# Expert-result combination in the mixture-of-experts phase: accumulating DMAs for the first five groups of token tiles, Vector engine adds for the last three

A Trainium2 kernel in raw Bass, reviewed for correctness before it was run.

## The reference

~~~python
import numpy as np
import jax
import jax.numpy as jnp
def _softmax(x, axis=-1):
    return jax.nn.softmax(x, axis=axis)
def _gelu(x):
    return jax.nn.gelu(x, approximate=True)
def _silu(x):
    return jax.nn.silu(x)
def _sigmoid(x):
    return jax.nn.sigmoid(x)
def _layernorm(x, axis=-1, eps=1e-05):
    m = jnp.mean(x, axis=axis, keepdims=True)
    v = jnp.var(x, axis=axis, keepdims=True)
    return (x - m) / jnp.sqrt(v + eps)
def _scatter_add(tgt, idx, src, axis=0):
    return tgt.at[idx].add(src)
def _segment_sum(src, seg, n):
    return jax.ops.segment_sum(src, seg, n)
kernel_name = 'mk_hybrid_d1_jaxref_r4_aa5c6a'
def setup_inputs(seed: int=0):
    np.random.seed(seed)
    _w = jnp.asarray
    def _L0_attn_a_setup():
        import jax, jax.numpy as jnp
        import numpy as np
        B, S, D = (4, 1024, 256)
        CHUNK = 64
        MAX_LR = 0.2
        MIN_DECAY = 0.5
        MAX_NORM = 30.0
        NORM_EPS = 1e-05
        def _forward(x, M_init, eta_w, eta_b, alpha_w, alpha_b, gate_w, gate_b, vg_w1, vg_w2):
            b, s, d = x.shape
            n_ch = s // CHUNK
            def value_gen(y):
                h = jax.nn.silu(y @ vg_w1.T) @ vg_w2.T
                return h + y
            x_chunks = x.reshape(b, n_ch, CHUNK, d).transpose(1, 0, 2, 3)
            M0 = jnp.broadcast_to(M_init, (b, d, d))
            def step(M, chunk):
                eta_tok = jax.nn.sigmoid(chunk @ eta_w + eta_b[0]) * MAX_LR
                alpha_tok = MIN_DECAY + jax.nn.sigmoid(chunk @ alpha_w + alpha_b[0]) * (1.0 - MIN_DECAY)
                eta = eta_tok.mean(axis=1)[:, None, None]
                alpha = alpha_tok.mean(axis=1)[:, None, None]
                outputs = jnp.einsum('bci,boi->bco', chunk, M)
                nrm = jnp.sqrt(jnp.sum(chunk * chunk, axis=-1, keepdims=True))
                keys = chunk / jnp.maximum(nrm, NORM_EPS)
                k_mean = keys.mean(axis=1)
                v_target = value_gen(outputs).mean(axis=1)
                Mk = jnp.einsum('boi,bi->bo', M, k_mean)
                err = v_target - Mk
                update = err[:, :, None] * k_mean[:, None, :]
                M_new = alpha * M + eta * update
                gate = jax.nn.sigmoid(k_mean @ gate_w + gate_b[0])[:, None, None]
                M_new = gate * M_new + (1.0 - gate) * M
                M_norm = jnp.sqrt(jnp.sum(M_new * M_new, axis=(-2, -1), keepdims=True))
                scale = jnp.minimum(MAX_NORM / (M_norm + 1e-06), 1.0)
                return (M_new * scale, outputs)
            M_final, outs = jax.lax.scan(step, M0, x_chunks)
            outs = outs.transpose(1, 0, 2, 3).reshape(b, s, d)
            final_out = value_gen(outs)
            return (final_out, M_final)
        def _reference_tuple_inner(x, M_init, eta_w, eta_b, alpha_w, alpha_b, gate_w, gate_b, vg_w1, vg_w2):
            return _forward(x, M_init, eta_w, eta_b, alpha_w, alpha_b, gate_w, gate_b, vg_w1, vg_w2)
        key = jax.random.key(seed)
        ks = jax.random.split(key, 10)
        return {'x': jax.random.normal(ks[0], (B, S, D), jnp.float32), 'M_init': jax.random.normal(ks[1], (D, D), jnp.float32) * 0.02, 'eta_w': jax.random.normal(ks[2], (D,), jnp.float32) * 0.02, 'eta_b': jax.random.normal(ks[3], (1,), jnp.float32), 'alpha_w': jax.random.normal(ks[4], (D,), jnp.float32) * 0.02, 'alpha_b': jax.random.normal(ks[5], (1,), jnp.float32), 'gate_w': jax.random.normal(ks[6], (D,), jnp.float32) * 0.02, 'gate_b': jax.random.normal(ks[7], (1,), jnp.float32), 'vg_w1': jax.random.normal(ks[8], (D, D), jnp.float32) * 0.02, 'vg_w2': jax.random.normal(ks[9], (D, D), jnp.float32) * 0.02}
    _L0_attn_a_in = _L0_attn_a_setup()
    def _L0_attn_b_setup():
        import jax, jax.numpy as jnp
        import numpy as np
        B, N, D_MODEL, H = (4, 512, 256, 16)
        key = jax.random.key(seed)
        k1, k2, k3 = jax.random.split(key, 3)
        x = jax.random.normal(k1, (B, N, D_MODEL), dtype=jnp.float32)
        Wqkv = jax.random.normal(k2, (3 * D_MODEL, D_MODEL), dtype=jnp.float32) * 0.02
        bqkv = jnp.zeros((3 * D_MODEL,), dtype=jnp.float32)
        Wo = jax.random.normal(k3, (D_MODEL, D_MODEL), dtype=jnp.float32) * 0.02
        bo = jnp.zeros((D_MODEL,), dtype=jnp.float32)
        return {'x': x, 'Wqkv': Wqkv, 'bqkv': bqkv, 'Wo': Wo, 'bo': bo}
    _L0_attn_b_in = _L0_attn_b_setup()
    def _L0_ffn_setup():
        import jax, jax.numpy as jnp
        import numpy as np
        B, S, H = (2, 1024, 256)
        E, K, I = (8, 2, 352)
        key = jax.random.key(seed)
        ks = jax.random.split(key, 9)
        sc = 0.02
        return {'hidden_states': jax.random.normal(ks[0], (B, S, H), jnp.float32), 'gate_w': jax.random.normal(ks[1], (E, H), jnp.float32) * sc, 'w_gate': jax.random.normal(ks[2], (E, H, I), jnp.float32) * sc, 'w_up': jax.random.normal(ks[3], (E, H, I), jnp.float32) * sc, 'w_down': jax.random.normal(ks[4], (E, I, H), jnp.float32) * sc, 'sw_gate': jax.random.normal(ks[5], (H, I), jnp.float32) * sc, 'sw_up': jax.random.normal(ks[6], (H, I), jnp.float32) * sc, 'sw_down': jax.random.normal(ks[7], (I, H), jnp.float32) * sc, 'shared_gate_w': jax.random.normal(ks[8], (1, H), jnp.float32) * sc}
    _L0_ffn_in = _L0_ffn_setup()
    _d = {'L0_attn_a_x': _L0_attn_a_in['x'], 'L0_attn_a_M_init': _L0_attn_a_in['M_init'], 'L0_attn_a_eta_w': _L0_attn_a_in['eta_w'], 'L0_attn_a_eta_b': _L0_attn_a_in['eta_b'], 'L0_attn_a_alpha_w': _L0_attn_a_in['alpha_w'], 'L0_attn_a_alpha_b': _L0_attn_a_in['alpha_b'], 'L0_attn_a_gate_w': _L0_attn_a_in['gate_w'], 'L0_attn_a_gate_b': _L0_attn_a_in['gate_b'], 'L0_attn_a_vg_w1': _L0_attn_a_in['vg_w1'], 'L0_attn_a_vg_w2': _L0_attn_a_in['vg_w2'], 'L0_attn_b_Wqkv': _L0_attn_b_in['Wqkv'], 'L0_attn_b_bqkv': _L0_attn_b_in['bqkv'], 'L0_attn_b_Wo': _L0_attn_b_in['Wo'], 'L0_attn_b_bo': _L0_attn_b_in['bo'], 'L0_ffn_gate_w': _L0_ffn_in['gate_w'], 'L0_ffn_w_gate': _L0_ffn_in['w_gate'], 'L0_ffn_w_up': _L0_ffn_in['w_up'], 'L0_ffn_w_down': _L0_ffn_in['w_down'], 'L0_ffn_sw_gate': _L0_ffn_in['sw_gate'], 'L0_ffn_sw_up': _L0_ffn_in['sw_up'], 'L0_ffn_sw_down': _L0_ffn_in['sw_down'], 'L0_ffn_shared_gate_w': _L0_ffn_in['shared_gate_w']}
    _x0 = _d['L0_attn_a_x']
    _d['L0_attn_a_x'] = jax.random.normal(jax.random.fold_in(jax.random.key(seed), 1), (4, 1024, 256), dtype=_x0.dtype)
    del _x0
    return _d
def reference(L0_attn_a_x, L0_attn_a_M_init, L0_attn_a_eta_w, L0_attn_a_eta_b, L0_attn_a_alpha_w, L0_attn_a_alpha_b, L0_attn_a_gate_w, L0_attn_a_gate_b, L0_attn_a_vg_w1, L0_attn_a_vg_w2, L0_attn_b_Wqkv, L0_attn_b_bqkv, L0_attn_b_Wo, L0_attn_b_bo, L0_ffn_gate_w, L0_ffn_w_gate, L0_ffn_w_up, L0_ffn_w_down, L0_ffn_sw_gate, L0_ffn_sw_up, L0_ffn_sw_down, L0_ffn_shared_gate_w):
    def _L0_attn_a_ref(x, M_init, eta_w, eta_b, alpha_w, alpha_b, gate_w, gate_b, vg_w1, vg_w2):
        import jax, jax.numpy as jnp
        import numpy as np
        B, S, D = (4, 1024, 256)
        CHUNK = 64
        MAX_LR = 0.2
        MIN_DECAY = 0.5
        MAX_NORM = 30.0
        NORM_EPS = 1e-05
        def _forward(x, M_init, eta_w, eta_b, alpha_w, alpha_b, gate_w, gate_b, vg_w1, vg_w2):
            b, s, d = x.shape
            n_ch = s // CHUNK
            def value_gen(y):
                h = jax.nn.silu(y @ vg_w1.T) @ vg_w2.T
                return h + y
            x_chunks = x.reshape(b, n_ch, CHUNK, d).transpose(1, 0, 2, 3)
            M0 = jnp.broadcast_to(M_init, (b, d, d))
            def step(M, chunk):
                eta_tok = jax.nn.sigmoid(chunk @ eta_w + eta_b[0]) * MAX_LR
                alpha_tok = MIN_DECAY + jax.nn.sigmoid(chunk @ alpha_w + alpha_b[0]) * (1.0 - MIN_DECAY)
                eta = eta_tok.mean(axis=1)[:, None, None]
                alpha = alpha_tok.mean(axis=1)[:, None, None]
                outputs = jnp.einsum('bci,boi->bco', chunk, M)
                nrm = jnp.sqrt(jnp.sum(chunk * chunk, axis=-1, keepdims=True))
                keys = chunk / jnp.maximum(nrm, NORM_EPS)
                k_mean = keys.mean(axis=1)
                v_target = value_gen(outputs).mean(axis=1)
                Mk = jnp.einsum('boi,bi->bo', M, k_mean)
                err = v_target - Mk
                update = err[:, :, None] * k_mean[:, None, :]
                M_new = alpha * M + eta * update
                gate = jax.nn.sigmoid(k_mean @ gate_w + gate_b[0])[:, None, None]
                M_new = gate * M_new + (1.0 - gate) * M
                M_norm = jnp.sqrt(jnp.sum(M_new * M_new, axis=(-2, -1), keepdims=True))
                scale = jnp.minimum(MAX_NORM / (M_norm + 1e-06), 1.0)
                return (M_new * scale, outputs)
            M_final, outs = jax.lax.scan(step, M0, x_chunks)
            outs = outs.transpose(1, 0, 2, 3).reshape(b, s, d)
            final_out = value_gen(outs)
            return (final_out, M_final)
        def _reference_tuple_inner(x, M_init, eta_w, eta_b, alpha_w, alpha_b, gate_w, gate_b, vg_w1, vg_w2):
            return _forward(x, M_init, eta_w, eta_b, alpha_w, alpha_b, gate_w, gate_b, vg_w1, vg_w2)
        return _reference_tuple_inner(x, M_init, eta_w, eta_b, alpha_w, alpha_b, gate_w, gate_b, vg_w1, vg_w2)[0]
    def _L0_attn_b_ref(x, Wqkv, bqkv, Wo, bo):
        import jax, jax.numpy as jnp
        import numpy as np
        B, N, D_MODEL, H = (4, 512, 256, 16)
        b, n, _ = x.shape
        qkv = x @ Wqkv.T + bqkv
        qkv = qkv.reshape(b, n, H, -1).transpose(0, 2, 1, 3)
        q, k, v = jnp.split(qkv, 3, axis=-1)
        scale = k.shape[-1] ** 0.5
        scores = jnp.einsum('bhqd,bhkd->bhqk', q, k) / scale
        attn = jax.nn.softmax(scores, axis=-1)
        out = jnp.einsum('bhqk,bhkd->bhqd', attn, v)
        out = out.transpose(0, 2, 1, 3).reshape(b, n, -1)
        return out @ Wo.T + bo
    def _L0_ffn_ref(hidden_states, gate_w, w_gate, w_up, w_down, sw_gate, sw_up, sw_down, shared_gate_w):
        import jax, jax.numpy as jnp
        import numpy as np
        B, S, H = (2, 1024, 256)
        E, K, I = (8, 2, 352)
        b, s, h = hidden_states.shape
        x = hidden_states.reshape(-1, h)
        logits = jnp.einsum('th,eh->te', x, gate_w)
        probs = jax.nn.softmax(logits.astype(jnp.float32), axis=-1)
        topk_w, topk_i = jax.lax.top_k(probs, K)
        topk_w = topk_w / jnp.sum(topk_w, axis=-1, keepdims=True)
        combine = jnp.sum(jax.nn.one_hot(topk_i, E, dtype=topk_w.dtype) * topk_w[..., None], axis=1)
        combine = combine.astype(x.dtype)
        g = jnp.einsum('th,ehi->eti', x, w_gate)
        u = jnp.einsum('th,ehi->eti', x, w_up)
        eo = jnp.einsum('eti,eih->eth', jax.nn.silu(g) * u, w_down)
        out = jnp.einsum('te,eth->th', combine, eo)
        sg = jax.nn.sigmoid(jnp.einsum('th,oh->to', x, shared_gate_w))
        so = jax.nn.silu(x @ sw_gate) * (x @ sw_up) @ sw_down
        out = out + sg * so
        return out.reshape(b, s, h)
    x = L0_attn_a_x
    x = x + _L0_attn_a_ref(_layernorm(x, axis=-1), L0_attn_a_M_init, L0_attn_a_eta_w, L0_attn_a_eta_b, L0_attn_a_alpha_w, L0_attn_a_alpha_b, L0_attn_a_gate_w, L0_attn_a_gate_b, L0_attn_a_vg_w1, L0_attn_a_vg_w2)
    x = x + _L0_ffn_ref(_layernorm(x, axis=-1), L0_ffn_gate_w, L0_ffn_w_gate, L0_ffn_w_up, L0_ffn_w_down, L0_ffn_sw_gate, L0_ffn_sw_up, L0_ffn_sw_down, L0_ffn_shared_gate_w)
    x = x + _L0_attn_b_ref(_layernorm(x, axis=-1), L0_attn_b_Wqkv, L0_attn_b_bqkv, L0_attn_b_Wo, L0_attn_b_bo)
    x = x + _L0_ffn_ref(_layernorm(x, axis=-1), L0_ffn_gate_w, L0_ffn_w_gate, L0_ffn_w_up, L0_ffn_w_down, L0_ffn_sw_gate, L0_ffn_sw_up, L0_ffn_sw_down, L0_ffn_shared_gate_w)
    return x
_drawn_inputs = setup_inputs
def setup_inputs(seed=0):
    import zlib
    import numpy as np
    out = dict(_drawn_inputs(seed))
    spreads = {'L0_attn_b_bqkv': (0.0, 0.268), 'L0_attn_b_bo': (0.0, 0.1)}
    factors = {'L0_attn_a_eta_w': 200.0,
     'L0_attn_a_alpha_w': 79.035,
     'L0_attn_a_gate_w': 200.0,
     'L0_attn_a_vg_w1': 5.482,
     'L0_attn_a_vg_w2': 5.494,
     'L0_attn_b_Wqkv': 8.0,
     'L0_ffn_sw_gate': 2.964,
     'L0_ffn_sw_up': 2.937,
     'L0_ffn_sw_down': 2.933,
     'L0_ffn_shared_gate_w': 8.0}
    for name, (base, spread) in spreads.items():
        noise = np.random.default_rng([zlib.crc32(name.encode()), seed]).standard_normal(out[name].shape)
        drawn = base * np.exp(spread * noise) if base else spread * noise
        out[name] = jnp.asarray(drawn.astype(out[name].dtype))
    for name, factor in factors.items():
        out[name] = (out[name] * factor).astype(out[name].dtype)
    return out
~~~

## The kernel before

This version passed the check below.

Parts that the change does not touch are left out, as marked.

~~~python
import concourse.bass as bass
from concourse import mybir
from contextlib import ExitStack
F32 = mybir.dt.float32
I32 = mybir.dt.int32
U32 = mybir.dt.uint32
BF16 = mybir.dt.bfloat16
F32R = mybir.dt.float32r
ALU = mybir.AluOpType
ACT = mybir.ActivationFunctionType
AX = mybir.AxisListType
P = 128
B, S, D = 4, 1024, 256
TOKENS = B * S
NT = TOKENS // P
KD = D // P
E, TOPK, I = 8, 2, 352
SHARED = E
IP = -(-I // P) * P
KI = IP // P
NBT = (TOKENS * TOPK) // P + E
NB = NBT - 1
XW = D + 16
SRC = 6
AHEAD = 4
LOOK = 4
BESIDE = (TOKENS // P - LOOK) // LOOK
NA = LOOK + 17
PIECE = 8
GU = 2 * I
RC = E + 2
NS = NT + NB
EPS = 1e-5
def new_semaphore(nc, sems, name):
    sems.append(nc.alloc_semaphore(name))
# ... lines 36 to 41 left out
        nc.tensor.matmul(bank[:, :].rearrange("p (r t) -> p r t", t=P), ones[:, :], ones[:, None, :].to_broadcast([P, 4, P]),
                         start=True, stop=True)
def ffn_phase(nc, tag, X, stats, ident, ones, work, W, weights_loaded, xn_d, ys, out=None):
    ctx = ExitStack()
    sems = []
    ctx.callback(release, nc, sems)
    with ctx:
        sb = lambda n, s, d=F32: ctx.enter_context(nc.sbuf_tensor(f"{tag}_{n}", s, d))
        sem = lambda n: new_semaphore(nc, sems, f"{tag}_{n}")
        GS = 4
        flat = work[:, :, :].rearrange("p t d -> p (t d)")
        GOT = 3
        part = lambda first, size: flat[:, first:first + size]
        hidT = [part(u * IP, IP).rearrange("p (k t) -> p k t", k=KI) for u in range(2)]
        upper = part(2 * IP, P)
        src = [part(4 * D + u * XW, XW) for u in range(SRC)]
        late_src = [rows for u, rows in enumerate(src) if 4 * D + (u + 1) * XW <= (NT - GOT * GS * TOPK) * D]
        LATES = len(late_src)
        got = [work[:, NT - (g + 1) * GS * TOPK:NT - g * GS * TOPK, :].rearrange("p (t k) d -> p t k d", k=TOPK) for g in range(GOT)]
        yb = [part(3 * D, D), part(4 * D + SRC * XW, D)]
        extra_src = [work[:, 13 + u, :] for u in range(BESIDE)]
        extra_T = [work[:, 20 + u, :].rearrange("p (k t) -> p k t", k=KD) for u in range(2)]
        eq, pk0, pk1, lg2, both = [work[:, 22 + u, :].rearrange("p (t e) -> p t e", e=E) for u in range(5)]
        pk = [pk0, pk1]
        tot, cum, exc, slot = [work[:, 27 + u, :].rearrange("p (e t) -> p e t", e=E) for u in range(4)]
# ... lines 67 to 75 left out
        H = sb("gate_up_high", [P, KD, E * GU], F32R)
# ... lines 77 to 88 left out
        FIRST = LOOK + BESIDE
        EX = NT - LOOK
        half_gate = sb("half_gate", [P, NT]); half_gap = sb("half_gap", [P, NT])
        iota8 = sb("iota8", [P, E])
        iotab = sb("iotab", [1, NBT])
        mx = [sb(f"mx{k}", [P, NT]) for k in range(TOPK)]
        ix = sb("ix", [P, NT])
        gap = sb("gap", [P, NT])
        pick = sb("pick", [P, NBT, TOPK]); y_weight = sb("y_weight", [P, NBT])
        sg = sb("sg", [P, NT])
        cnt = sb("cnt", [P, E])
# ... lines 100 to 103 left out
        CH = TOPK * NT
# ... lines 105 to 114 left out
        ps = [ctx.enter_context(nc.psum_tensor(f"{tag}_ps{i}", [P, 512], F32)) for i in range(8)]
# ... lines 116 to 127 left out
        x_stored = [sem(f"x_stored{u}") for u in range(BESIDE)]
        early_loaded = [sem(f"early_loaded{u}") for u in range(SRC - 2)]
        due = sem("due")
        src_ready = sem("src_ready")
        src_loaded = [sem(f"src_loaded{u}") for u in range(SRC)]
        T_done = sem("T_done"); srcT_ready = sem("srcT_ready")
        g_done = sem("g_done"); u_done = sem("u_done"); silu_done = sem("silu_done")
        hid_ready = sem("hid_ready"); hT_done = sem("hT_done"); hidT_ready = sem("hidT_ready"); hidT_split = sem("hidT_split")
        down_high = sem("down_high"); down_rest = sem("down_rest")
        d_done = sem("d_done"); d_used = sem("d_used")
        y_ready = sem("y_ready")
        y_sent = [sem(f"y_sent{u}") for u in range(SRC)]
        cw_ready = sem("cw_ready"); cw_stored = sem("cw_stored")
        hot_ready = sem("hot_ready"); lane_done = sem("lane_done")
        late_loaded = [sem(f"late_loaded{u}") for u in range(LATES)]
        got_loaded = [sem(f"got_loaded{g}") for g in range(GOT)]
        by_dve = sem("by_dve"); out_stored = sem("out_stored")
        LAST = NA + NB
        kind = lambda n: "shared" if n < NA else "routed" if n < LAST else "late"
        tile = lambda n, k: n if k == "shared" else n - NB
        ring = lambda n: 2 + (n - LOOK) % (SRC - 2)
        buffer = lambda n: (src[n % 2] if n < LOOK else src[ring(n)] if n < NA else src[(n - NA) % SRC] if n < LAST else late_src[(n - LAST) % LATES])
        sent_by = lambda u: 16 * len(range(u, NB, SRC))
        FOUND = LOOK + 4 + CH // PIECE + 1
        EACH = 4
        SPLIT_HIGH = {LOOK + 5: range(0, 1), LOOK + 6: range(1, 2), LOOK + 7: range(2, 3), LOOK + 8: range(3, 4),
                      FOUND + 1: range(4, 7), FOUND + 2: range(7, 10), FOUND + 3: range(10, 12)}
        SPLIT_REST = {FOUND - 1: range(0, 1), FOUND: range(1, 3), FOUND + 1: range(3, 5), FOUND + 2: range(5, 8),
                      FOUND + 3: range(8, 10), FOUND + 4: range(10, 12)}
        def down_piece(i):
            k, j = (i // EACH - 1) % KI, i % EACH
            some = (slice(None), k, slice(j * E // EACH, (j + 1) * E // EACH), slice(None))
            return W["down"][some], D_high[k][some[0], some[2], :], W["down_rest"][some]
        results = ys[0:TOPK * TOKENS, :].rearrange("(p t k) d -> p t k d", t=NT, k=TOPK)
        FOURS = NT // GS
        kept = xn_d.rearrange("(p t) d -> p t d", t=NT)
        block = ctx.enter_context(nc.Block())
        @block.sync
        def _(sp):
            for n in range(LOOK):
                sp.wait_ge(src_ready, n + 1)
                sp.dma_start(kept[:, n, 0:D], src[n % 2][:, 0:D]).then_inc(xn_stored[n % 2], 16)
                for x in range(n * BESIDE, (n + 1) * BESIDE):
                    sp.wait_ge(x_src, x + 1)
                    sp.dma_start(kept[:, LOOK + x, 0:D], extra_src[x % BESIDE]).then_inc(x_stored[x % BESIDE], 16)
            for n in range(LOOK, NA):
                x = n - LOOK
                sp.wait_ge(x_stored[x % BESIDE], 16 * (x // BESIDE + 1))
                if n >= LOOK + SRC - 2:
                    sp.wait_ge(T_done, n - (SRC - 2) + 1)
                sp.dma_start(src[ring(n)][:, 0:D], kept[:, n, 0:D]).then_inc(early_loaded[ring(n) - 2], 16)
                if n == LOOK + 9:
                    sp.wait_ge(cw_ready, 1)
                    sp.dma_start(kept[:, :, D:XW], cw[:, :, :]).then_inc(cw_stored, 16)
            def late_rows(l):
                if l < LATES:
                    sp.wait_ge(hid_ready, NA + (NB - 1 - l) // SRC * SRC + l + 1)
                else:
                    sp.wait_ge(T_done, LAST + l - LATES + 1)
                sp.dma_start(late_src[l % LATES][:, 0:D], kept[:, NA + l, 0:D]).then_inc(late_loaded[l % LATES], 16)
            def rows_of(g):
                if g >= GOT:
                    sp.wait_ge(by_dve, g - GOT + 1)
                sp.dma_start(got[g % GOT][:, :, :, :], results[:, g * GS:(g + 1) * GS, :, :]).then_inc(got_loaded[g % GOT], 16)
            for l in range(LATES + 2):
                late_rows(l)
            for u in range(SRC):
                sp.wait_ge(y_sent[u], sent_by(u))
            for g in range(GOT):
                rows_of(g)
            late_rows(LATES + 2)
            for g in range(GOT, FOURS):
                if LATES + g < NT - NA:
                    late_rows(LATES + g)
                rows_of(g)
            for l in range(LATES + FOURS, NT - NA):
                late_rows(l)
            if out is not None:
                for g in range(FOURS):
                    end = min((g + 1) * GS, NT - 1)
                    sp.wait_ge(by_dve, g + 1)
                    sp.wait_ge(d_used, end)
                    sp.dma_start(out[:, g * GS:end, :], X[:, g * GS:end, :]).then_inc(out_stored, 16)
                sp.wait_ge(d_used, NT)
                sp.dma_start(out[:, NT - 1:NT, :], X[:, NT - 1:NT, :]).then_inc(out_stored, 16)
                sp.wait_ge(out_stored, 16 * (FOURS + 1))
        @block.gpsimd
        def _(pool):
            nc.gpsimd.memset(eps[:, :], EPS).then_inc(eps_set, 1)
            nc.gpsimd.iota(iota8[:, :], [[1, E]], base=-E, channel_multiplier=0,
                           allow_small_or_imprecise_dtypes=True)
            nc.gpsimd.iota(iotab[:, :], [[1, NBT]], base=0, channel_multiplier=0,
                           allow_small_or_imprecise_dtypes=True)
# ... lines 221 to 228 left out
            nc.gpsimd.iota(lane[:, :], [[1, 1]], base=0, channel_multiplier=1, allow_small_or_imprecise_dtypes=True)
            nc.gpsimd.iota(dump[:, :], [[P, NBT]], base=TOPK * (TOKENS + 1), channel_multiplier=1,
                           allow_small_or_imprecise_dtypes=True).then_inc(consts_done, 1)
            def fetch(j):
                u = j % SRC
                if j >= SRC:
                    pool.wait_ge(y_sent[u], j // SRC * 16)
                    pool.sem_inc(due, 1)
                elif j >= 2:
                    pool.wait_ge(T_done, max(n for n in range(LOOK, NA) if ring(n) == j) + 1)
                nc.gpsimd.indirect_dma_start(
                    out=src[u][:, :], out_offset=None, in_=xn_d,
                    in_offset=bass.IndirectOffsetOnAxis(ap=slots_i[:, j, 0:1].bitcast(U32), axis=0)
                ).then_inc(src_loaded[u], 16)
            def send(j):
                pool.wait_ge(y_ready, j + 1)
                pool.sem_inc(due, 1)
                nc.gpsimd.indirect_dma_start(
                    out=ys, out_offset=bass.IndirectOffsetOnAxis(ap=slots_i[:, j, 1:2].bitcast(U32), axis=0),
                    in_=yb[j % 2][:, :], in_offset=None).then_inc(y_sent[j % SRC], 16)
            pool.wait_ge(slots_ready, 1)
            for u in range(2):
                pool.wait_ge(xn_stored[u], 16 * (LOOK // 2))
            for u in range(BESIDE):
                pool.wait_ge(x_stored[u], 16 * (EX // BESIDE))
            pool.wait_ge(cw_stored, 16)
            for j in range(AHEAD):
                fetch(j)
            for j in range(NB):
                if j + AHEAD < NB:
                    fetch(j + AHEAD)
                send(j)
        @block.scalar
        def _(act):
            def deviations(i, some):
                act.wait_ge(var_done, i + 1)
                nc.scalar.activation(rstd[:, some], mv[:, some, 1], ACT.Sqrt, bias=eps[:, :]).then_inc(std_done, 1)
            def shared_high(k):
                nc.scalar.copy(router[:, k, :], W["gate_up"][:, k, (E + 1) * GU:])
                nc.scalar.copy(W["shared_high"][:, k, :], W["gate_up"][:, k, E * GU:]).then_inc(w_shared, 1)
            act.wait_ge(weights_loaded[0], weights_loaded[1])
            shared_high(0)
            act.wait_ge(eps_set, 1)
            deviations(0, slice(0, FIRST))
            shared_high(1)
            def weights_high(i):
# ... lines 275 to 307 left out
            def y_out(n, s, sent=None):
                act.wait_ge(d_done, n + 1)
                if sent is not None:
                    act.wait_ge(y_sent[(s - 2) % SRC], sent)
                nc.scalar.activation(yb[s % 2][:, :], psD[:, 0:D], ACT.Copy, scale=y_weight[:, bass.ds(n - NA, 1)]).then_inc(y_ready, 1)
            def choice_weights():
                act.wait_ge(chosen, 2)
                nc.scalar.activation(half_gap[:, :], gap[:, :], ACT.Tanh, scale=0.5).then_inc(cw_done, 1)
            def step(n, k):
# ... lines 317 to 344 left out
                before = here - 1
                if NA <= before and (k == "routed" or before < LAST):
                    j = before - NA
                    y_out(n - 1, j % SRC, None if j < 2 else ((j - 2) // SRC + 1) * 16)
            HIGHS = (range(0, 5), range(5, 10), range(10, 16))
            source_out(0, 0)
            extra_out(0)
            deviations(1, slice(FIRST, NT))
            nc.scalar.preload_act_table(ACT.Silu)
            for n in range(NS):
                step(n, kind(n))
            if out is None:
                nc.scalar.preload_act_table(ACT.Sqrt)
            hidden_out(NS - 1, (NS - 1) % 2)
        @block.vector
        def _(dve):
# ... lines 361 to 415 left out
            def choose(k):
                over_e = lambda v: v[:, :, None].to_broadcast([P, NT, E])
                index = iota8[:, None, :].to_broadcast([P, NT, E])
                at = lg[:, :, 0:E] if k == 0 else lg2[:, :, :]
                nc.vector.tensor_reduce(mx[k][:, :], at, AX.X, ALU.max)
                dve.drain()
                nc.vector.tensor_tensor(eq[:, :, :], at, over_e(mx[k]), ALU.is_equal)
                dve.drain()
                nc.vector.tensor_tensor(eq[:, :, :], eq[:, :, :], index, ALU.mult)
                dve.drain()
                nc.vector.tensor_reduce(ix[:, :], eq[:, :, :], AX.X, ALU.min)
                dve.drain()
                nc.vector.tensor_tensor(pk[k][:, :, :], index, over_e(ix), ALU.is_equal)
# ... lines 429 to 461 left out
            def positions():
# ... lines 463 to 466 left out
                dve.drain()
                for k in range(TOPK):
                    nc.vector.tensor_tensor(eq[:, :, :], pk[k][:, :, :], slot[:, :, :].rearrange("p e t -> p t e"), ALU.mult)
                    dve.drain()
# ... lines 471 to 480 left out
            def one_hots(i):
                c = slice(i * PIECE, (i + 1) * PIECE)
                over = lambda v, n: v[:, c, None].to_broadcast([P, PIECE, n])
                if i:
# ... lines 485 to 494 left out
            def slots():
# ... lines 496 to 506 left out
                nc.vector.tensor_scalar(slots_i[:, :, 0], place[:, :], 0.0, None, ALU.max)
                nc.vector.scalar_tensor_tensor(row_of[:, :], place[:, :], float(TOPK), pick[:, :, 1], ALU.mult, ALU.add)
                nc.vector.tensor_tensor(empty[:, :], empty[:, :], dump[:, :], ALU.mult)
                dve.drain()
                nc.vector.tensor_tensor(slots_i[:, :, 1], empty[:, :], row_of[:, :], ALU.add).then_inc(slots_ready, 1)
            def block_experts():
# ... lines 513 to 516 left out
                dve.drain()
                nc.vector.tensor_scalar(bexi[:, :], bex[:, :], float(E - 1), None, ALU.min).then_inc(bex_done, 1)
            def weight_of(n, u):
                mine = pick[:, bass.ds(n - NA, 1), :].rearrange("p a k -> p (a k)")
                nc.vector.scalar_tensor_tensor(mine, u[:, D:D + TOPK], 1.0, mine, ALU.mult, ALU.mult,
                                               accum_out=y_weight[:, bass.ds(n - NA, 1)])
            def hidden_rest(n):
                dve.wait_ge(hidT_ready, n + 1)
# ... lines 525 to 530 left out
                    nc.vector.tensor_tensor(rest, raw, high, ALU.subtract).then_inc(down_rest, 1)
            def hidden(n, u, routed=None):
                dve.wait_ge(u_done, n + 1)
                if routed is not None:
                    weight_of(n, routed)
                dve.wait_ge(silu_done, n + 1)
                nc.vector.tensor_tensor(hid[u][:, 0:I], hid[u][:, 0:I], psU[u][:, 0:I], ALU.mult).then_inc(hid_ready, 1)
            def add_shared(n, u, t):
                dve.wait_ge(d_done, n + 1)
                nc.vector.scalar_tensor_tensor(X[:, t, :], psD[:, 0:D], sg[:, bass.ds(t, 1)], X[:, t, :],
                                               ALU.mult, ALU.add).then_inc(d_used, 1)
            def combine(g, shared_added):
                at, t = got[g % GOT], g * GS
                dve.wait_ge(got_loaded[g % GOT], 16 * (g // GOT + 1))
                nc.vector.tensor_tensor(at[:, :, 0, :], at[:, :, 0, :], at[:, :, 1, :], ALU.add)
                dve.drain()
                dve.wait_ge(d_used, shared_added)
                nc.vector.tensor_tensor(X[:, t:t + GS, :], X[:, t:t + GS, :], at[:, :, 0, :], ALU.add).then_inc(by_dve, 1)
            def row_stats(t):
                nc.vector.bn_stats(stats[:, t, :], X[:, t, :])
            def source(n, u, t):
                dve.wait_ge(T_done, n - 1)
                dve.wait_ge(xn_stored[u], n // 2 * 16)
                normalise(src[u], t).then_inc(src_ready, 1)
            def step(n, k, between=None):
                ahead, here = n + 2, n
# ... lines 557 to 573 left out
                if not look and here + 2 < NS:
                    source_rest(n + 2, here % 2)
                if between is not None:
                    between()
                if k == "shared":
# ... lines 579 to 583 left out
            RESTS = (((0, 1), (2, 3, 4)), ((5, 6), (7, 8, 9)), (range(10, 15), (15,)))
            spreads(slice(0, FIRST))
            reciprocals(0, slice(0, FIRST))
            normalise(src[0], 0).then_inc(src_ready, 1)
            extra(0)
# ... lines 589 to 591 left out
            shared_rest(1)
            spreads(slice(FIRST, NT))
            normalise(src[1], 1).then_inc(src_ready, 1)
            for x in range(2, BESIDE):
                extra(x)
            nc.vector.memset(hid[0][:, I:IP], 0.0)
            reciprocals(1, slice(FIRST, NT))
            extras(1, range(4))
            hidden(0, 0)
            extras(1, range(4, BESIDE))
            source_rest(1, 1)
            finding = {LOOK: choose_first, LOOK + 1: lambda: choose(1), LOOK + 2: counts, LOOK + 3: positions,
                       FOUND - 1: block_experts, FOUND: slots}
            for n in range(NA):
                i = n - LOOK - 4
                if i == 0:
                    choice_weights()
                step(n, "shared", finding.get(n, (lambda: one_hots(i)) if 0 <= i < CH // PIECE else None))
            for n in range(NA, LAST):
                step(n, "routed")
            for n in range(LAST, NS):
                t = n - NB
                step(n, "late")
                g = t - NA - 2
                if t == NT - 1:
                    dve.wait_ge(by_dve, FOURS)
                    if out is None:
                        for first in range(2 * GS):
                            row_stats(first)
                add_shared(n, n % 2, t)
                if 0 <= g < FOURS:
                    combine(g, min(t + 1, (g + 1) * GS))
        @block.tensor
        def _(pe):
            def transpose_rows(bank, u):
                for k in range(KD):
                    last = nc.tensor.transpose(bank[:, k * P:(k + 1) * P], u[:, k * P:(k + 1) * P], ident[:, :])
                return last
            def extra_in(x):
                pe.wait_ge(x_src, x + 1)
                n, i = divmod(x, BESIDE)
                if i == 1:
                    pe.wait_ge(srcT_split, n + 1)
                elif x:
                    pe.wait_ge(x_srcT, x if i == 0 else x - 1)
                transpose_rows(psX[i % 2], extra_src[i]).then_inc(x_T, 1)
# ... lines 638 to 656 left out
            def rows_in(n, b, k, loaded):
                if k == "routed":
                    pe.wait_ge(src_loaded[loaded[0]], loaded[1])
                elif k == "late":
                    pe.wait_ge(late_loaded[(n - LAST) % LATES], 16 * ((n - LAST) // LATES + 1))
                elif n < LOOK:
                    pe.wait_ge(src_ready, n + 1)
                else:
                    pe.wait_ge(early_loaded[ring(n) - 2], 16 * ((n - LOOK) // (SRC - 2) + 1))
                if not (isinstance(n, int) and n == 0):
                    pe.wait_ge(srcT_split, n)
# ... lines 668 to 696 left out
            def gate_up(n, u, e, under_gate=None):
                gate_up_begin(n)
                for half in range(2):
                    gate_up_pass(n, u, e, half, False, False)
                    gate_up_pass(n, u, e, half, False, True)
                    gate_up_pass(n, u, e, half, True, False)
                    if half == 0 and under_gate is not None:
                        under_gate()
            def hidden_T(n, u, split_before=None):
                pe.wait_ge(hid_ready, n + 1)
                if not (isinstance(n, int) and n == 0):
                    pe.wait_ge(hidT_ready, n)
                if split_before is not None:
                    pe.wait_ge(hidT_split, split_before)
                for k in range(KI):
                    last = nc.tensor.transpose(psH[:, k * P:(k + 1) * P], hid[u][:, k * P:(k + 1) * P], ident[:, :])
                last.then_inc(hT_done, 1)
            def down(n, u, e, before, routed=False):
                pe.wait_ge(hidT_ready, n + 1)
                if before == "shared":
                    pe.wait_ge(d_used, n)
                    if n == LOOK:
                        pe.wait_ge(lg_ready, 1)
                elif before == "routed":
                    pe.wait_ge(y_ready, n - NA)
                elif before == "late":
                    pe.wait_ge(d_used, n - NB)
                if routed:
                    for stationary, rests in ((hidT_high, False), (hidT_high, True), (hidT_rest, False)):
                        if stationary is hidT_rest:
                            pe.wait_ge(hidT_split, n - NA + 1)
                        for k in (range(KI - 1, -1, -1) if stationary is hidT_rest else range(KI)):
                            first = stationary is hidT_high and not rests and k == 0
                            if rests:
                                nc.tensor.matmul(psD[:, 0:D], stationary[:, k, :], W["down_rest"][:, k, e, :], start=False, stop=False)
                            else:
                                last = nc.tensor.matmul(psD[:, 0:D], stationary[:, k, :], D_high[k][:, e, :], start=first,
                                                        stop=(stationary is hidT_rest and k == 0))
                    last.then_inc(d_done, 1)
                    return
# ... lines 737 to 740 left out
            def expert(n, k):
                if k != "routed":
                    return SHARED
                return pe.value_load(bexi[0:1, bass.ds(n - NA, 1)], min_val=0, max_val=E - 1)
            def look_step(n):
                first, u = n * BESIDE, n % 2
# ... lines 747 to 765 left out
            def step(n, k, known, more):
                here = n
                here_e, before_e = known if known is not None else (expert(n, k), None)
                if here < LOOK:
                    extra_in(n * BESIDE)
                if here:
                    hidden_T(n - 1, (here - 1) % 2, n - 1 - NA if here >= 2 and kind(here - 2) == "routed" else None)
                if 0 < here <= LOOK:
                    if here >= 2:
                        pe.wait_ge(d_used, here - 1)
                    extra_logits(n * BESIDE - 1)
                if here < LOOK:
# ... lines 778 to 780 left out
                if here + 1 < NS:
                    nk = kind(here + 1)
                    loaded = None
                    if nk == "routed":
                        j = here + 1 - NA
                        loaded = (j % SRC, (j // SRC + 1) * 16)
                    rows_in(n + 1, buffer(here + 1), nk, loaded)
                if LOOK + 6 <= here < LOOK + 6 + CH // PIECE:
# ... lines 789 to 791 left out
                next_e = expert(n + 1, kind(here + 1)) if more else None
                if here and before_e is None:
                    before_e = expert(n - 1, kind(here - 1))
                if here:
                    if here - 1 == NA:
                        pe.wait_ge(down_rest, EACH * KI)
                    down(n - 1, (here - 1) % 2, before_e, kind(here - 2) if here >= 2 else None, kind(here - 1) == "routed")
# ... lines 799 to 803 left out
            for n in range(NS):
                if n == NA:
                    pe.wait_ge(bex_done, 1)
                    pe.wait_ge(w_rest, KD + KD * E)
                known = step(n, kind(n), known, n + 1 < NS and n + 1 != NA)
                known = known if known[0] is not None else None
            hidden_T(NS - 1, (NS - 1) % 2)
            down(NS - 1, (NS - 1) % 2, SHARED, "late")
            if out is None:
                keep_running(nc, psG[NS % 2], ones, 2)
CHUNK = 64
NC = S // CHUNK
HALVES = P // CHUNK
XC = CHUNK + 2
ROWS = NC * B
MAX_LR, MIN_DECAY, MAX_NORM, NORM_EPS = 0.2, 0.5, 30.0, 1e-5
def memory_phase(nc, tag, X, x_loaded, stats, ident, ones, work, m0T, w1T, w2T, weights_loaded, rates_w, rates_b, gate_w, gate_b, later_loads):
# ... lines 821 to 823 left out
    with ctx:
        sb = lambda n, s, d=F32: ctx.enter_context(nc.sbuf_tensor(f"{tag}_{n}", s, d))
        sem = lambda n: new_semaphore(nc, sems, f"{tag}_{n}")
        ROUND = 4
# ... lines 828 to 836 left out
        G = take(NC * B * XC).rearrange("p (c b x) -> p c b x", b=B, x=XC)
# ... lines 838 to 844 left out
        MEANS = 2 * HALVES
        BESIDES = NT // B * MEANS + P
# ... lines 847 to 858 left out
        A = [sb(f"A{v}", [P, B]) for v in range(2)]; n2 = sb("n2", [P, B]); n2c = sb("n2c", [P, B]); cA = sb("cA", [P, B])
        f = sb("f", [P, B]); rA = sb("rA", [P, B]); t2 = sb("t2", [P, 2, B]); root = sb("root", [P, B]); scl = sb("scl", [P, B])
        halfpow = sb("halfpow", [P, B])
        ET = sb("ET", [P, KD, NC, B]); Erow = take(D)
# ... lines 863 to 865 left out
        ps = [ctx.enter_context(nc.psum_tensor(f"{tag}_ps{i}", [P, 512], F32)) for i in range(8)]
# ... lines 867 to 870 left out
        TB = NT // B
# ... lines 872 to 883 left out
        END_BANKS = (psO[1][0], psO[1][1], psF, psO[0][0])
# ... lines 885 to 921 left out
        def _(act):
            nc.scalar.preload_act_table(ACT.Sqrt)
            def deviations(b):
                tiles = slice(b * TB, (b + 1) * TB)
                act.wait_ge(var_done, b + 1)
                nc.scalar.activation(rstd[:, tiles], mv[:, tiles, 1], ACT.Sqrt, bias=eps[:, :]).then_inc(std_done, 1)
            def norms(b):
                tiles = slice(b * TB, (b + 1) * TB)
                act.wait_ge(ss_done, b + 1)
                nc.scalar.sqrt(nrm[:, tiles], ss[:, tiles]).then_inc(nrm_done, 1)
            def chunks_out(b, i):
                act.wait_ge(T_done, b * TB + i + 1)
# ... lines 934 to 986 left out
        def _(dve):
# ... lines 988 to 994 left out
            def deviations(b):
                tiles = slice(b * TB, (b + 1) * TB)
                dve.wait_ge(std_done, b + 1)
                nc.vector.reciprocal(rstd[:, tiles], rstd[:, tiles])
                dve.drain()
            def norms(b):
                tiles = slice(b * TB, (b + 1) * TB)
                nc.vector.tensor_tensor(ss[:, tiles], mv[:, tiles, 1], rstd[:, tiles], ALU.mult)
                dve.drain()
                nc.vector.tensor_tensor(ss[:, tiles], ss[:, tiles], rstd[:, tiles], ALU.mult)
                dve.drain()
                nc.vector.tensor_scalar(ss[:, tiles], ss[:, tiles], float(D), NORM_EPS ** 2,
                                        ALU.mult, ALU.max).then_inc(ss_done, 1)
            def mean_weights(b):
                tiles = slice(b * TB, (b + 1) * TB)
                dve.wait_ge(nrm_done, b + 1)
                nc.vector.reciprocal(nrm[:, tiles], nrm[:, tiles])
                if b == 0:
                    dve.wait_ge(consts, 1)
                dve.drain()
                halves = half[:, None, :].to_broadcast([P, TB, HALVES])
                mean_w = mean_ident[b % 2][:, 0:TB * MEANS].rearrange("p (i c) -> p i c", c=MEANS)
                nc.vector.tensor_tensor(mean_w[:, :, 0:HALVES], nrm[:, tiles, None].to_broadcast([P, TB, HALVES]),
                                        halves, ALU.mult)
                nc.vector.tensor_copy(mean_w[:, :, HALVES:], halves).then_inc(meanw_done, 1)
# ... lines 1020 to 1053 left out
            for b in range(B):
                for i in range(TB):
# ... lines 1056 to 1061 left out
                    if b + 1 < B:
# ... lines 1063 to 1076 left out
                        if i == TB - 1:
                            mean_weights(b + 1)
                    elif i == 1:
                        constants()
                    elif i == 2:
                        memory_constants()
                    elif i == 3:
                        dve.wait_ge(xT_ready, (B - 1) * TB)
                        means_out(0)
                    elif i in (4, 5):
                        means_out(i - 3)
            dve.wait_ge(xT_ready, NT)
# ... lines 1089 to 1128 left out
            def step(tq, v, no_result, first=False, last_step=False):
# ... lines 1130 to 1176 left out
                dve.drain()
                nc.vector.tensor_scalar(scl[:, :], scl[:, :], MAX_NORM, 1.0, ALU.mult, ALU.min)
                dve.drain()
                if not first:
# ... lines 1181 to 1339 left out
HEADS, HD = 16, 16
GROUP = 4
NG = HEADS // GROUP
CT = 4
CW = CT * P
NCH = TOKENS // CW
QT = S // P
HALF = 512
PARTS = 3
PART_RUNS = [(0, PARTS, 0, 0), (3, 2, 0, 1), (5, 1, 0, 2)]
KROWS = 6 * HD
MROWS = KROWS + 3
TWO_MINUS_ONES = -(1.0 + 0xBF80 / 2.0 ** 23)
VC = HD + 1
UNITS = QT * GROUP
SLOTS = 2 * QT
SHARE = UNITS // SLOTS
LEAD = 4
E_BANKS = 3
PV_COLS = HALF // 2
# ... lines 1360 to 1384 left out
LOADS = 2 * len(PART_RUNS) + 1
# ... lines 1386 to 1438 left out
def attention_phase(nc, tag, X, stats, ident, identb, ones, wqk, wv, bqk, bv, bo, weights_loaded, qk_d, v_d, O, own_weights):
# ... lines 1440 to 1442 left out
    with ctx:
        sb = lambda n, s, d=F32: ctx.enter_context(nc.sbuf_tensor(f"{tag}_{n}", s, d))
        sem = lambda n: new_semaphore(nc, sems, f"{tag}_{n}")
# ... lines 1446 to 1448 left out
def qkv_phase(nc, tag, X, stats, ident, identb, ones, wqk, wv, bqk, bv, weights_loaded, a, qk_d, v_d, own_weights):
# ... lines 1450 to 1452 left out
    with ctx:
        sb = lambda n, s, d=F32: ctx.enter_context(nc.sbuf_tensor(f"{tag}_{n}", s, d))
        sem = lambda n: new_semaphore(nc, sems, f"{tag}_{n}")
# ... lines 1456 to 1458 left out
        NM = 2 * KD
# ... lines 1460 to 1462 left out
        ps = [ctx.enter_context(nc.psum_tensor(f"{tag}_ps{i}", [P, 512], F32)) for i in range(6)]
        psT, psQ, psV = ps[0:2], ps[2:4], ps[4:6]
        psS = ctx.enter_context(nc.psum_tensor(f"{tag}_psS", [P, 2, HALF], F32))
# ... lines 1466 to 1472 left out
        STORES = 16 * NM * P // (HD * GROUP)
        LATER = NCH // 2 - 1
        later = lambda c: slice(2 * (c + 1) * CT, 2 * (c + 2) * CT)
        BESIDE, MAX_AT = 3, NM + CT
        early = [(0, v) for v in range(UNITS)] + [(1, v) for v in range(LEAD * SHARE)]
        PER = -(-len(early) // ((NCH - BESIDE) * MAX_AT))
# ... lines 1479 to 1672 left out
MAX_T = (SLOTS - LEAD, SLOTS - LEAD + 1)
SUMS_T = (2, QT + 2)
# ... lines 1675 to 1685 left out
def scores_phase(nc, tag, X, ident, identb, bo, a, qk_d, v_d, O):
# ... lines 1687 to 1689 left out
    with ctx:
        sb = lambda n, s, d=F32: ctx.enter_context(nc.sbuf_tensor(f"{tag}_{n}", s, d))
        sem = lambda n: new_semaphore(nc, sems, f"{tag}_{n}")
# ... lines 1693 to 1697 left out
        psS = [ctx.enter_context(nc.psum_tensor(f"{tag}_psS{h}", [P, 2, HALF], F32)) for h in range(2)]
        psE = [ctx.enter_context(nc.psum_tensor(f"{tag}_psE{h}", [P, HALF], F32)) for h in range(E_BANKS)]
        psO = ctx.enter_context(nc.psum_tensor(f"{tag}_psO", [P, HALF], F32))
# ... lines 1701 to 1704 left out
        EARLY = 4
# ... lines 1706 to 1886 left out
def out_projection_phase(nc, tag, X, stats, ident, ones, wo, weights_loaded, O, own_loads, own_zeros):
# ... lines 1888 to 1890 left out
    with ctx:
        sb = lambda n, s, d=F32: ctx.enter_context(nc.sbuf_tensor(f"{tag}_{n}", s, d))
        sem = lambda n: new_semaphore(nc, sems, f"{tag}_{n}")
        oT = [sb(f"oT{u}", [P, KD, P]) for u in range(2)]
        psT = [ctx.enter_context(nc.psum_tensor(f"{tag}_psT{u}", [P, 512], F32)) for u in range(2)]
        psY = [ctx.enter_context(nc.psum_tensor(f"{tag}_psY{u}", [P, 512], F32)) for u in range(2)]
# ... lines 1897 to 1944 left out
def memory_moe_attention_moe_kernel(nc, x, m0T, w1T, w2T, rates_w, rates_b, gate_w, gate_b,
                                    gate_up, down_a, down_b, wqk, wv, wo, bqk, bv, bo, out):
    ctx = ExitStack()
    with ctx:
        def alloc(where, name, shape, dtype=F32):
            return where.enter_context(nc.sbuf_tensor(name, shape, dtype))
        X = alloc(ctx, "X", [P, NT, D])
# ... lines 1952 to 1954 left out
        W = {"work_at": nc.sbuf_base}
        work = alloc(ctx, "work", [P, NT, D])
        xn_d = nc.dram_tensor("normalised_rows", [TOKENS, XW], F32).ap()
        ys = nc.dram_tensor("expert_rows", [TOPK * TOKENS + NBT * P, D], F32).ap()
        qk_d = nc.dram_tensor("query_key_parts", [2, B, NG, PARTS, HD, GROUP, S], BF16).ap()
        v_d = nc.dram_tensor("values", [B, P, QT, HEADS * VC], F32).ap()
        sem = lambda n: ctx.enter_context(nc.semaphore(n))
# ... lines 1962 to 1968 left out
        with first_half:
# ... lines 1970 to 1990 left out
            with nc.Block() as block:
                @block.sync
                def _(sp):
                    for q, loaded in enumerate(x_loaded):
                        tiles = slice(q * NT // len(x_loaded), (q + 1) * NT // len(x_loaded))
                        sp.dma_start(X[:, tiles, :], x[:, tiles, :]).then_inc(loaded, 16)
                @block.vector
                def _(dve):
# ... lines 1999 to 2045 left out
def kernel(**inputs):
# ... lines 2047 to 2078 left out
    for name, v in arrays.items():
        v = np.ascontiguousarray(v)
        feeds[f"in_{name}_dram"] = v
        args.append(nc.dram_tensor(f"in_{name}_dram", v.shape, mybir.dt.from_np(v.dtype), kind="ExternalInput").ap())
    args.append(nc.dram_tensor("out_0_dram", (P, NT, D), F32, kind="ExternalOutput").ap())
# ... lines 2084 to 2087 left out
~~~

## The change

The late part of the expert phase has the Vector engine add both routed expert rows of every token into `X`, in eight groups of four tiles. This version hands the first five groups to the Pool queue, which adds the rows from DRAM straight into `X` with accumulating DMAs, one per group and expert choice. The Vector engine keeps only the last three groups, each with its own staging buffer, so the sync queue no longer waits for a staging buffer to come free. The row statistics for the next phase move earlier, to steps where the first two groups are already complete.

~~~diff
--- before.py
+++ after.py
@@ -50,8 +50,10 @@
         sem = lambda n: new_semaphore(nc, sems, f"{tag}_{n}")
         GS = 4
         flat = work[:, :, :].rearrange("p t d -> p (t d)")
         GOT = 3
+        FOURS = NT // GS
+        BY_DMA = FOURS - GOT
         part = lambda first, size: flat[:, first:first + size]
         hidT = [part(u * IP, IP).rearrange("p (k t) -> p k t", k=KI) for u in range(2)]
         upper = part(2 * IP, P)
         src = [part(4 * D + u * XW, XW) for u in range(SRC)]
@@ -140,9 +142,9 @@
         cw_ready = sem("cw_ready"); cw_stored = sem("cw_stored")
         hot_ready = sem("hot_ready"); lane_done = sem("lane_done")
         late_loaded = [sem(f"late_loaded{u}") for u in range(LATES)]
         got_loaded = [sem(f"got_loaded{g}") for g in range(GOT)]
-        by_dve = sem("by_dve"); out_stored = sem("out_stored")
+        by_dve = sem("by_dve"); added = [sem(f"added{g}") for g in range(BY_DMA)]; out_stored = sem("out_stored")
         LAST = NA + NB
         kind = lambda n: "shared" if n < NA else "routed" if n < LAST else "late"
         tile = lambda n, k: n if k == "shared" else n - NB
         ring = lambda n: 2 + (n - LOOK) % (SRC - 2)
@@ -158,9 +160,8 @@
             k, j = (i // EACH - 1) % KI, i % EACH
             some = (slice(None), k, slice(j * E // EACH, (j + 1) * E // EACH), slice(None))
             return W["down"][some], D_high[k][some[0], some[2], :], W["down_rest"][some]
         results = ys[0:TOPK * TOKENS, :].rearrange("(p t k) d -> p t k d", t=NT, k=TOPK)
-        FOURS = NT // GS
         kept = xn_d.rearrange("(p t) d -> p t d", t=NT)
         block = ctx.enter_context(nc.Block())
         @block.sync
         def _(sp):
@@ -185,28 +186,24 @@
                 else:
                     sp.wait_ge(T_done, LAST + l - LATES + 1)
                 sp.dma_start(late_src[l % LATES][:, 0:D], kept[:, NA + l, 0:D]).then_inc(late_loaded[l % LATES], 16)
             def rows_of(g):
-                if g >= GOT:
-                    sp.wait_ge(by_dve, g - GOT + 1)
-                sp.dma_start(got[g % GOT][:, :, :, :], results[:, g * GS:(g + 1) * GS, :, :]).then_inc(got_loaded[g % GOT], 16)
+                sp.dma_start(got[g - BY_DMA][:, :, :, :], results[:, g * GS:(g + 1) * GS, :, :]).then_inc(got_loaded[g - BY_DMA], 16)
             for l in range(LATES + 2):
                 late_rows(l)
             for u in range(SRC):
                 sp.wait_ge(y_sent[u], sent_by(u))
-            for g in range(GOT):
+            for g in range(BY_DMA, FOURS):
                 rows_of(g)
-            late_rows(LATES + 2)
-            for g in range(GOT, FOURS):
-                if LATES + g < NT - NA:
-                    late_rows(LATES + g)
-                rows_of(g)
-            for l in range(LATES + FOURS, NT - NA):
+            for l in range(LATES + 2, NT - NA):
                 late_rows(l)
+            for g in range(BY_DMA):
+                sp.wait_ge(added[g], 16 * TOPK)
             if out is not None:
                 for g in range(FOURS):
                     end = min((g + 1) * GS, NT - 1)
-                    sp.wait_ge(by_dve, g + 1)
+                    if g >= BY_DMA:
+                        sp.wait_ge(by_dve, g - BY_DMA + 1)
                     sp.wait_ge(d_used, end)
                     sp.dma_start(out[:, g * GS:end, :], X[:, g * GS:end, :]).then_inc(out_stored, 16)
                 sp.wait_ge(d_used, NT)
                 sp.dma_start(out[:, NT - 1:NT, :], X[:, NT - 1:NT, :]).then_inc(out_stored, 16)
@@ -257,8 +254,17 @@
             for j in range(NB):
                 if j + AHEAD < NB:
                     fetch(j + AHEAD)
                 send(j)
+            for u in range(SRC):
+                pool.wait_ge(y_sent[u], sent_by(u))
+            pool.wait_ge(d_used, BY_DMA * GS)
+            for k in range(TOPK):
+                for g in range(BY_DMA):
+                    tiles = slice(g * GS, (g + 1) * GS)
+                    if k:
+                        pool.wait_ge(added[g], 16 * k)
+                    pool.dma_start(X[:, tiles, :], results[:, tiles, k, :], accum_op=ALU.add).then_inc(added[g], 16)
         @block.scalar
         def _(act):
             def deviations(i, some):
                 act.wait_ge(var_done, i + 1)
@@ -539,10 +545,10 @@
                 dve.wait_ge(d_done, n + 1)
                 nc.vector.scalar_tensor_tensor(X[:, t, :], psD[:, 0:D], sg[:, bass.ds(t, 1)], X[:, t, :],
                                                ALU.mult, ALU.add).then_inc(d_used, 1)
             def combine(g, shared_added):
-                at, t = got[g % GOT], g * GS
-                dve.wait_ge(got_loaded[g % GOT], 16 * (g // GOT + 1))
+                at, t = got[g - BY_DMA], g * GS
+                dve.wait_ge(got_loaded[g - BY_DMA], 16)
                 nc.vector.tensor_tensor(at[:, :, 0, :], at[:, :, 0, :], at[:, :, 1, :], ALU.add)
                 dve.drain()
                 dve.wait_ge(d_used, shared_added)
                 nc.vector.tensor_tensor(X[:, t:t + GS, :], X[:, t:t + GS, :], at[:, :, 0, :], ALU.add).then_inc(by_dve, 1)
@@ -611,17 +617,22 @@
                 step(n, "routed")
             for n in range(LAST, NS):
                 t = n - NB
                 step(n, "late")
-                g = t - NA - 2
                 if t == NT - 1:
-                    dve.wait_ge(by_dve, FOURS)
-                    if out is None:
-                        for first in range(2 * GS):
-                            row_stats(first)
+                    dve.wait_ge(by_dve, GOT)
                 add_shared(n, n % 2, t)
-                if 0 <= g < FOURS:
-                    combine(g, min(t + 1, (g + 1) * GS))
+                if t - NA == 3:
+                    combine(BY_DMA, t + 1)
+                elif t - NA == 5:
+                    combine(BY_DMA + 1, t + 1)
+                elif t == NT - 2:
+                    combine(BY_DMA + 2, t + 1)
+                elif out is None and t - NA in (7, 8):
+                    g = t - NA - 7
+                    dve.wait_ge(added[g], 16 * TOPK)
+                    for first in range(g * GS, (g + 1) * GS):
+                        row_stats(first)
         @block.tensor
         def _(pe):
             def transpose_rows(bank, u):
                 for k in range(KD):
~~~

## The check

The check is the build for the chip, then a run in the instruction-level simulator with its race detector on. The run must end, and the outputs must be finite and agree with the reference within bounds. The ways it can end:

A. it passes
B. a data race: two accesses to the same memory (SBUF, PSUM or DRAM) that nothing orders, a PSUM bank conflict among them
C. a semaphore race: a wait that different increments can meet, or an increment or clear that is not ordered with a wait and can change what the wait sees
D. deadlock or hang: instructions wait on each other for ever, whether the build finds the cycle, the simulator stops, or the run times out
E. NaN or inf turns up in an output or on the way
F. wrong values: finite, but they differ from the reference by more than the check allows
G. a read of memory that was never written or still holds another tile's data, or an access out of bounds
H. the build refuses the kernel: no space, an operand or instruction that the hardware rules do not allow, or a check of the builder such as low-precision accumulation
I. the chip stops the program with an error

## The review, before the run

Sizes: NT=32, NB=71, NA=21, LAST=92, NS=103, FOURS=8, GOT=3, BY_DMA=5. Late steps are n=92..102, so t=21..31.

**Accumulating DMAs into `X[:, 0:20, :]`.**
- Earlier writers are `add_shared` for tiles 0..19. `pool.wait_ge(d_used, BY_DMA * GS)` waits for 20, and DVE increments in tile order. Safe.
- The source `results` is complete after `pool.wait_ge(y_sent[u], sent_by(u))`: 192 for u=0..4, 176 for u=5.
- The k=1 DMA on a group waits for `added[g]` at 16, so the two read-modify-writes do not overlap. Different groups touch disjoint tiles.
- The DMA engines page of the Trainium skill allows accumulation only on the Pool queue and requires this semaphore wait. Both hold, and both sides are fp32.
- Readers are `row_stats`, behind `added[g]` at 32, and the output store, behind SP's wait on every `added[g]`. That wait also retires the DMAs before the block ends.

**Staging buffers.** Groups 5, 6, 7 go to `got[0..2]`, each loaded once after all `y_sent` waits. The overlap with `src[3..5]` and `yb[1]` is covered as before. `got_loaded` at 16 matches one load.

**SP order and deadlock.** `late_rows(0..4)` precede the `y_sent` waits, and `late_rows(5..10)` need `T_done` 95..100, which PE reaches in turn. Pool depends on no late step of DVE, so DVE's `added` waits at t=28 and 29 resolve. `by_dve` reaches 3, matching `GOT` and SP's waits of 1..3. No cycle.

**Branches.** t−NA of 3, 5, 7, 8 and t=30 (t−NA=9) are distinct. `row_stats` still covers tiles 0..7.

**`X` on the Vector engine, the doubtful place.**
- `combine(BY_DMA, t + 1)` at t=24 adds to tiles 20..23, all already given their shared part.
- `combine(BY_DMA + 1, t + 1)` at t=26 reads and writes tiles 24..27, but `d_used` is 27: tile 27 has no shared part yet. At n=98, `add_shared` reads and rewrites `X[:, 27, :]`. The sum commutes, but the second instruction must see the first one's write.
- The old schedule ran group 6 at t=29, when tile 27 was done. Its only group ahead of a shared add was group 7 (tile 31), guarded by `dve.wait_ge(by_dve, FOURS)`. The new guard `dve.wait_ge(by_dve, GOT)` still runs only at t=31. Nothing makes t=27 wait for `by_dve` at 2.

Could another wait order it? `add_shared(98)` waits for `d_done` 99, from PE's `down(98)`. That needs `hid_ready` 99, from `hidden(98)`. It also follows `rows_in(100)`, which needs `srcT_split` 100, apparently from `source_rest(99)`. Both seem to be issued in DVE step 97, before the combine. The first DVE increments after the combine are those of step 98, which this chain does not need. SP no longer waits for `by_dve` before its loads, so that path is gone too.

The `dve.drain()` in `combine` precedes its write to `X`, so it does not help. The Vector engine page of the skill says program order does not make a same-engine read after write safe. The kernel drains or waits at every visible adjacent dependency. The page also reports that one intervening instruction removed the stale read on silicon, and step 98 has some, so values may well be right; a detector that follows semaphores and drains would still report the pair. The unseen lines of `step` could hold a drain, but none is evident for a late step.

**Numerics.** `(X + r0) + r1` instead of `X + (r0 + r1)` changes only rounding.

Least trust: `elif t - NA == 5: combine(BY_DMA + 1, t + 1)` followed by `add_shared` of tile 27.

A 0.33, B 0.56, C 0.02, D 0.02, E 0.01, F 0.02, G 0.01, H 0.03, I 0.00

Forecast: B.

## The result

The version failed with a data race.

~~~text
RaceCondition: Single-core race (core 0)
READ(X) without proper synchronization with prior op WRITE(X) which is DVE instruction #1195, but this READ is only synchronized with DVE instructions through #1194.
Prior Instruction I-5375 : DVE TensorTensor wait:S[moe1_d_used]>=27 out=[dt.float32@X_set+6144:[[8192, 128], [1, 1024]]] in=[dt.float32@X_set+6144:[[8192, 128], [1, 1024]], dt.float32@work_set+4096:[[8192, 128], [512, 4], [1, 256]]] op=AluOpType.add  update:S[moe1_by_dve]++1
Current Instruction I-5382 : DVE TensorScalarPtr wait:S[moe1_d_done]>=99 out=[dt.float32@X_set+6912:[[8192, 128], [1, 256]]] in=[dt.float32@moe1_ps6_set:[[512, 128], [1, 256]], dt.float32@moe1_sg_set+27:[[32, 128], [1, 1]], dt.float32@X_set+6912:[[8192, 128], [1, 256]]] op0=AluOpType.mult reverse0=False op1=AluOpType.add reverse1=False apply_transpose=False is_tensor_scalar_addr=False is_scalar_tensor_tensor=True is_tensor_tensor_scan=False negate_second_output=False  update:S[moe1_d_used]++1
~~~

## The repair

A later version passed the same check. Against the failing version:

~~~diff
--- before.py
+++ after.py
@@ -617,19 +617,19 @@
                 step(n, "routed")
             for n in range(LAST, NS):
                 t = n - NB
                 step(n, "late")
                 if t == NT - 1:
                     dve.wait_ge(by_dve, GOT)
                 add_shared(n, n % 2, t)
                 if t - NA == 3:
                     combine(BY_DMA, t + 1)
-                elif t - NA == 5:
+                elif t - NA == 6:
                     combine(BY_DMA + 1, t + 1)
                 elif t == NT - 2:
                     combine(BY_DMA + 2, t + 1)
                 elif out is None and t - NA in (7, 8):
                     g = t - NA - 7
                     dve.wait_ge(added[g], 16 * TOPK)
                     for first in range(g * GS, (g + 1) * GS):
                         row_stats(first)
         @block.tensor
~~~

## Why

The fault is one trip of the late loop in the Vector engine's code. The new schedule has `elif t - NA == 5: combine(BY_DMA + 1, t + 1)`. With `NA` = 21 that is t = 26, and `BY_DMA + 1` is group 6, which covers `X` tiles 24 to 27.

`add_shared` raises `d_used` once per tile, in tile order. At t = 26 the call passes `shared_added` = 27, so the wait is satisfied when tiles 0 to 26 have their shared part. Tile 27 does not have it yet. `combine` still reads and rewrites it, then raises `by_dve`.

On the next trip, t = 27 and n = t + `NB` = 27 + 71 = 98. `add_shared(n, n % 2, t)` waits for `d_done` at 99, then reads and rewrites `X[:, 27, :]`. That read must see the write from `combine`. The only guard on `by_dve` in this loop is `dve.wait_ge(by_dve, GOT)`, under `if t == NT - 1`, that is, at t = 31. The `dve.drain()` inside `combine` stands before its write to `X`, so it does not cover that write.

The message matches number for number:
- The prior instruction waits for `moe1_d_used` at 27, writes `X_set+6144`, which is 24 × 256, for 1024 elements, and raises `moe1_by_dve`.
- The current instruction waits for `moe1_d_done` at 99 and touches `X_set+6912`, which is 27 × 256. Its gate is `moe1_sg_set+27`.
- The read is synchronised with DVE only through #1194, and the write is #1195. So the path through the Tensor engine to `d_done` at 99 does not carry the write.

The earlier schedule did not meet this. It ran `combine(g, ...)` with `g = t - NA - 2`, so group 6 came at t = 29 with a wait of `min(30, 28)` = 28, after tile 27 was finished. Only group 7 ran ahead of a shared add, that of tile 31, and the `by_dve` wait at `NT - 1` covered it. Moving group 6 three trips earlier created a second such case and brought no wait with it.

The repair changes one condition, to `t - NA == 6`, which is t = 27. There `add_shared` for tile 27 is issued first in the same trip. `combine(BY_DMA + 1, t + 1)` then waits for `d_used` at 28, which that `add_shared` raises. The next trip touches tile 28, outside group 6. The two accesses are now ordered by a semaphore in the other direction, so this is a cure and not a silencing of the check. Slot 6 was free: slots 3, 7, 8 and 9 (t = `NT - 2`) were the others in use.

The accumulating DMAs, the one-load-per-buffer staging, the moved `row_stats` and the changed waits on `got_loaded` and `by_dve` are the same in the version that passed. They are not the cause. Group 5 at t = 24 and group 7 at t = 30 also stayed as they were.

A different cure would keep slot 5 and put `dve.wait_ge(by_dve, 2)` before `add_shared` at t = 27 (not run).

The run does not say which instruction #1194 is, nor whether the values in the failing version would have been right.

## On a chip

Possibly: the Vector engine page of the Trainium skill measured that a same-engine read after a write with no semaphore can see the tail of the write stale, and tile 27 is the tail of the group's output, so some of its routed values could be lost there. The same page found that one intervening Vector instruction removed the effect, and `step(n, "late")` stands between the two here, so harm on a chip is not established; no chip run is shown.

## The review in hindsight

The review was right in both letter and place. The deciding step was to put numbers on the new slots one at a time: at t = 26 it set the group's tiles, "24..27", against the count, "`d_used` is 27", and saw that tile 27 still had a shared add to come. It then looked for a guard and found "Nothing makes t=27 wait for `by_dve` at 2."

It also followed the path through `d_done` 99 back to DVE steps before the combine, and judged that this path would not carry the write. The tool's #1194 against #1195 bears that out. It noted as well that the drain in `combine` comes before the write to `X`, which a quick reader could take for protection.

Its list of safe places held up: apart from slot 5 becoming slot 6, none of them changed in the version that passed.

## What to carry to other kernels

When work is moved earlier in a schedule, recompute for each moved step which elements are already finished at its new trip. Any element that is not finished now has a later writer, and that writer must be ordered after the moved step. A guard that covered the one such case in the old order need not cover a new one. Program order on the Vector engine, or a drain placed before the write, does not order a later read of that write.
